# A change to a kernel

A Trainium2 kernel in raw Bass. Each change is traced through the code before it is run; then its result is given, and at the end why.

## The inputs

From the reference program:

~~~python
kernel_name = 'mk_decoder_postln_d2_seqx_r8_98fb0b'
~~~

The reference program's inputs, by name, type and shape:

~~~text
x: float32 [8, 128, 512]
ctx_4096: float32 [8, 128, 512]
mask_1x1xSxS2_ff0: float32 [1, 1, 128, 128]
L0_attn_w_down: float32 [128, 512]
L0_attn_b_down: float32 [128]
L0_attn_w_up: float32 [512, 128]
L0_attn_b_up: float32 [512]
L0_attn_gate1: float32 []
L0_attn_hy_in_w: float32 [552, 128]
L0_attn_hy_conv_w: float32 [288, 1, 7]
L0_attn_hy_conv_b: float32 [288]
L0_attn_hy_dt_bias: float32 [4]
L0_attn_hy_A_log: float32 [4]
L0_attn_hy_D: float32 [4]
L0_attn_hy_fcD_w: float32 [4, 256]
L0_attn_hy_norm_w: float32 [256]
L0_attn_hy_out_w: float32 [128, 256]
L0_xattn_Wq: float32 [1536, 512]
L0_xattn_Wk: float32 [384, 512]
L0_xattn_Wv: float32 [384, 512]
L0_xattn_Wo: float32 [512, 1536]
L0_ffn_gate_w: int32 [512, 1792]
L0_ffn_gate_z: int32 [4, 1792]
L0_ffn_gate_s: float32 [4, 1792]
L0_ffn_up_w: int32 [512, 1792]
L0_ffn_up_z: int32 [4, 1792]
L0_ffn_up_s: float32 [4, 1792]
L0_ffn_down_w: int32 [1792, 512]
L0_ffn_down_z: int32 [14, 512]
L0_ffn_down_s: float32 [14, 512]
L1_attn_w_qkv: float32 [1536, 512]
L1_attn_b_qkv: float32 [1536]
L1_attn_w_out: float32 [512, 512]
L1_attn_b_out: float32 [512]
L1_xattn_Wq: float32 [4096, 512]
L1_xattn_Wk: float32 [1024, 512]
L1_xattn_Wv: float32 [1024, 512]
L1_xattn_Wo: float32 [512, 4096]
L1_xattn_q_norm_w: float32 [128]
L1_xattn_k_norm_w: float32 [128]
L1_ffn_W: float32 [512, 512]
L1_ffn_b: float32 [512]
L1_ffn_A: float32 [8, 16, 512]
L1_ffn_B: float32 [8, 512, 16]
L1_ffn_router_W: float32 [8, 512]
L1_ffn_router_b: float32 [8]
~~~

## The kernel

This version passes the check below. Parts that the changes do not touch are left out, as marked.

~~~python
import itertools
import math
from contextlib import ExitStack
import numpy as np
import concourse.bass as bass
from concourse import mybir
from concourse.alu_op_type import AluOpType as ALU
FP32 = mybir.dt.float32
F32R = mybir.dt.float32r
INT32 = mybir.dt.int32
ACT = mybir.ActivationFunctionType
AX = mybir.AxisListType.X
P = 128
B, S, D = 8, 128, 512
KC = D // P
TOK = B * S
HALF = 512
# ... lines 18 to 22 left out
class Memory:
    def __init__(self, sb):
# ... lines 25 to 29 left out
        self.ident, self.ones = sb("ident", [P, P]), sb("ones", [P, P])
        self.minus_half = sb("minus_half", [P, 32])
        self.stats, self.meanvar = sb("stats", [P, B, 6]), sb("meanvar", [P, B, 2])
        self.var, self.rstd = sb("var", [P, B]), sb("rstd", [P, B])
        self.norm_bank = None
class Late:
    def __init__(self, sb):
        self.q_hi, self.q_lo = (sb("late_" + n, [P, 2, KC, D], F32R) for n in ("q_hi", "q_lo"))
        self.kv_hi, self.kv_lo = (sb("late_" + n, [P, 2, KC, 2 * P], F32R) for n in ("kv_hi", "kv_lo"))
        self.o_hi, self.o_lo = (sb("late_" + n, [P, 2, KC, D], F32R) for n in ("o_hi", "o_lo"))
        self.r_w, self.r_b = sb("late_r_w", [P, KC, B]), sb("late_r_b", [B, B])
        self.raw_o = sb("late_raw_o", [P, KC, D])
        self.bias = self.raw_o[:, 1, :]
class Chain:
    def __init__(self, eng, sem, per=0, turn=0):
        self.eng, self.sem, self.base, self.n, self.per = eng, sem, turn * per, 0, per
    def step(self, ins):
        self.n += 1
        ins.then_inc(self.sem, 1)
        self.eng.wait_ge(self.sem, self.base + self.n)
    def end(self):
        assert self.n == self.per, (self.n, self.per)
def first_q(m):
# ... lines 53 to 58 stand in the diff
    return pe.matmul(out, a_hi, b_lo, start=False, stop=last)
def norm_sems(sem, tag):
    return {n: sem(f"{tag}_{n}") for n in (
            "stats", "aggr", "var", "rstd", "x", "turned", "hi", "lo")}
def norm_vector(dve, m, s, transposed=True):
    for b in range(B):
        dve.bn_stats(m.stats[:, b, :], m.xtok[:, b, :]).then_inc(s["stats"], 1)
    dve.wait_ge(s["stats"], B)
    for b in range(B):
        dve.bn_aggr(m.meanvar[:, b, :], m.stats[:, b, :]).then_inc(s["aggr"], 1)
    dve.wait_ge(s["aggr"], B)
    dve.tensor_scalar(m.var[:, :], m.meanvar[:, :, 1], LN_EPS, None, ALU.add).then_inc(s["var"], 1)
    dve.wait_ge(s["rstd"], 1)
    for b in range(B + 2):
        if b < B:
            dve.tensor_scalar(m.xtok[:, b, :], m.xtok[:, b, :], m.meanvar[:, b, 0:1], m.rstd[:, b:b + 1],
                              ALU.subtract, ALU.mult).then_inc(s["x"], 1)
        if transposed and b >= 2:
            t = b - 2
# ... lines 78 to 83 left out
def norm_tensor(pe, m, s):
    for b in range(B):
# ... lines 86 to 88 left out
        for c in range(KC):
            last = pe.transpose(m.norm_bank[b % 2][:, c * P:(c + 1) * P], m.xtok[:, b, c * P:(c + 1) * P], m.ident[:, :])
# ... lines 91 to 99 left out
L = B
# ... lines 101 to 104 left out
def hydra_stage(nc, m, io, sem):
    with ExitStack() as ctx:
# ... lines 107 to 153 left out
        bank = [pb(f"bank{i}") for i in range(6)]
        skip_bank = pb("skip_bank", L * NH)
        ld = {n: sem("hy_ld_" + n) for n in ("x0", "x1", "gelu", "in", "conv", "small", "up", "ctx", "kv")}
        s = {n: sem("hy_" + n) for n in (
            "ident", "consts", "mid", "mid_act", "wconv", "w_out", "alpha", "alpha_exp", "a_exp", "na", "z_mm",
# ... lines 159 to 163 left out
        with nc.Block() as block:
            @block.sync
            def _(sp_):
# ... lines 167 to 186 left out
            def _(pool):
# ... lines 188 to 200 left out
                pool.memset(m.ident[:, :], 0.0).then_inc(s["ident"], 1)
                pool.wait_ge(s["ident"], 1)
                pool.affine_select(out=m.ident[:, :], in_=m.ident[:, :], compare_op=ALU.not_equal, fill=1.0, base=0,
                                   pattern=[[-1, P]], channel_multiplier=1).then_inc(s["ident"], 1)
# ... lines 205 to 216 left out
            def _(pe):
                def z_and_dt(i, t):
# ... lines 219 to 225 left out
                    pe.matmul(bank[t % 2][:, 0:ZDT], u[:, token(t)], w_zdt[:, :], start=True, stop=True).then_inc(s["z_mm"], 1)
                def conv(i, t):
# ... lines 228 to 231 left out
                    for k in range(first, TAPS):
                        last = pe.matmul(bank[2 + t % 4][:, 0:CONV], u[:, token(t - (TAPS - 1) + k)], w_conv[:, k, :],
                                         start=k == first, stop=k == TAPS - 1)
                    last.then_inc(s["c_mm"], 1)
                def turn_xs(i, t):
# ... lines 237 to 241 left out
                    for c in range(2):
                        last = pe.transpose(bank[t % 2][:, c * P:(c + 1) * P], xbc[:, t, c * P:(c + 1) * P], m.ident[:, :])
# ... lines 244 to 249 left out
                def mixed_sum(i, t):
# ... lines 251 to 254 left out
                    for src in SUMMED:
                        last = pe.matmul(bank[2 + t % 2][:, 0:DIN], m.ident[:, :], prod[n % PRODS][:, src, :], start=src == 0, stop=src == L - 1)
                    last.then_inc(s["y_mm"], 1)
                def turn_y(i, t):
# ... lines 259 to 262 left out
                    for c in range(2):
                        last = pe.transpose(bank[4 + t % 2][:, c * P:(c + 1) * P], yz[:, t % GATED, c * P:(c + 1) * P], m.ident[:, :])
                    last.then_inc(s["y_tr"], 1)
                def project_out(i, t):
                    n = L * i + t
                    pe.wait_ge(s["y_T"], n + 1)
                    if t >= 2:
                        pe.wait_ge(s["u"], n - 1)
                    for c in range(2):
                        last = pe.matmul(bank[t % 2][:, 0:DM], yT[:, t % 2, c, :], w_out[:, c, :], start=c == 0, stop=c == 1)
                    last.then_inc(s["o_mm"], 1)
                def turn_u(i, t):
                    n = L * i + t
                    pe.wait_ge(s["o_out"], n + 1)
                    pe.transpose(bank[t % 2][:, DM:2 * DM], u_tok[:, t % 2, :], m.ident[:, :]).then_inc(s["u_tr"], 1)
                pe.wait_ge(ld["gelu"], 32)
                for h in range(2):
                    pe.wait_ge(ld[f"x{h}"], 16)
                    for c in range(KC):
                        last = pe.matmul(bank[2 + h][:, :], w_down[:, c, :], xT0[:, c, h * HALF:(h + 1) * HALF],
                                         start=c == 0, stop=c == KC - 1)
# ... lines 284 to 289 stand in the diff
                    if i == 0:
                        pe.wait_ge(s["wconv"], 1)
                        pe.wait_ge(s["w_out"], 2)
                    for t in range(L):
                        conv(i, t)
                        if t >= 3:
                            turn_xs(i, t - 3)
                        if t >= 5:
                            skip(i, t - 5)
                    for t in range(L - 3, L):
# ... lines 300 to 310 stand in the diff
                            turn_u(i, t - 4)
                pe.wait_ge(ld["up"], 48)
                for b in range(B):
                    pe.wait_ge(s["mixed"], b // 4 + 1)
                    if b >= 2:
                        pe.wait_ge(s["resid"], b - 1)
                    pe.matmul(bank[2 + b % 2][:, :], hm[:, token(b)], w_up[:, :], start=True, stop=True).then_inc(s["up_mm"], 1)
            @block.scalar
            def _(act):
                def silu_xbc(i, t):
                    act.wait_ge(s["c_out"], L * i + t + 1)
                    act.activation(xbc[:, t, :], xbc[:, t, :], ACT.Silu).then_inc(s["xbc"], 1)
                def out_xsT(i, t):
                    act.wait_ge(s["xs_tr"], L * i + t + 1)
                    act.activation(xsT[:, :, token(t)], bank[t % 2][:, 0:DIN].rearrange("p (c n) -> p c n", c=2), ACT.Copy).then_inc(s["xs_T"], 1)
                def square(i, t):
                    n = L * i + t
                    act.wait_ge(s["yz"], n + 1)
                    if n:
                        act.wait_ge(s["ssq"], n)
                    act.activation(junk[:, :], yz[:, t % GATED, :], ACT.Square, accum_out=ssq[:, t:t + 1]).then_inc(s["ssq"], 1)
                def out_yT(i, t):
# ... lines 333 to 335 left out
                    act.activation(yT[:, t % 2, :, :], bank[4 + t % 2][:, 0:DIN].rearrange("p (c n) -> p c n", c=2), ACT.Copy).then_inc(s["y_T"], 1)
                def out_rows(i, t):
# ... lines 338 to 342 left out
                    act.activation(u_tok[:, t % 2, :], bank[t % 2][:, 0:DM], ACT.Copy, scale=rms[:, t:t + 1]).then_inc(s["o_out"], 1)
                def out_uT(i, t):
                    act.wait_ge(s["u_tr"], L * i + t + 1)
                    act.activation(uT[:, token(t)], bank[t % 2][:, DM:2 * DM], ACT.Copy).then_inc(s["u"], 1)
                for h in range(2):
                    act.wait_ge(s["mid"], h + 1)
                    act.activation(x_mid[:, h * HALF:(h + 1) * HALF], bank[2 + h][:, :], ACT.Gelu, bias=b_down[:, :]).then_inc(s["mid_act"], 1)
# ... lines 350 to 353 left out
                for i in range(LAYERS):
                    for t in range(L):
                        act.wait_ge(s["z_mm"], L * i + t + 1)
                        act.activation(z_act[:, t, :], bank[t % 2][:, 0:DIN], ACT.Silu)
                        act.activation(dt_raw[:, t, :, :].rearrange("p a h -> p (a h)"), bank[t % 2][:, DIN:ZDT], ACT.Copy).then_inc(s["z_out"], 1)
# ... lines 359 to 381 left out
            def _(dve):
                ch = Chain(dve, s["chain"])
                v, e, z, z2, q = sp[2], sp[1], sp[3], sp[4], sp[5]
                def conv_bias(i, t):
                    dve.wait_ge(s["c_mm"], L * i + t + 1)
                    dve.tensor_tensor(xbc[:, t, :], bank[2 + t % 4][:, 0:CONV], conv_b[:, :], ALU.add).then_inc(s["c_out"], 1)
# ... lines 388 to 453 left out
                def gated(i, t):
# ... lines 455 to 459 left out
                    dve.tensor_tensor(yz[:, t % GATED, :], bank[2 + t % 2][:, 0:DIN], z_act[:, t, :], ALU.mult).then_inc(s["yz"], 1)
# ... lines 461 to 512 left out
                for b in range(B):
                    dve.wait_ge(s["up_mm"], b + 1)
                    dve.tensor_tensor(m.xtok[:, b, :], m.xtok[:, b, :], bank[2 + b % 2][:, :], ALU.add).then_inc(s["resid"], 1)
def cross0_stage(nc, m, io, sem):
    G, HD, Q = 4, 96, 4
    ROW, BLOCKS = 32, 3
    FEATS = G * HD
    KEYS = 2 * P
    UNITS = Q * B
# ... lines 522 to 524 left out
    STEPS = UNITS + 4
    with ExitStack() as ctx:
# ... lines 527 to 539 left out
        kT = sb("kT", [P, BLOCKS, B, KEYS])
        v = sb("v", [P, B, 2, FEATS])
        qT = sb("qT", [P, 2, BLOCKS, 2 * P])
        prob = sb("prob", [P, 3, Q, KEYS])
        prT = sb("prT", [P, 2 * Q, P])
        peak, total, inv = (sb(n, [P, 3, Q]) for n in ("peak", "total", "inv"))
        score = pb("score", 4 * HALF)
        score4 = score[:, :].rearrange("p (r n) -> p r n", r=4)
        turn = pb("turn", 2 * HALF)
        pv, rows = pb("pv"), pb("rows")
        m.norm_bank = [pv, rows]
        s = {n: sem("xa0_" + n) for n in (
            "k_hi", "k_lo", "v_hi", "v_lo", "ld_q", "ld_o", "ld_next", "hi", "split_q", "split_o", "pre_mm", "pre_ev", "q_mm", "q",
            "score", "peak", "exp", "inv", "norm", "turn", "prT", "pv", "out_hi", "out_lo", "rows", "add")}
# ... lines 554 to 568 left out
        with nc.Block() as block_:
            @block_.sync
            def _(sp):
# ... lines 572 to 592 left out
            def _(pool):
# ... lines 594 to 623 left out
                for t in range(STEPS):
# ... lines 625 to 627 left out
                    if t < UNITS:
                        pool.wait_ge(s["inv"], t + 1)
                        pool.tensor_tensor(prob[:, t % 3, :, :], prob[:, t % 3, :, :], bc(inv[:, t % 3, :], 2, [P, Q, KEYS]),
# ... lines 631 to 638 left out
            def _(pe):
# ... lines 640 to 649 left out
                def queries(f, out):
                    p = f // 2
                    i, cols = p // 4, slice(p % 4 * 2 * P, (p % 4 + 1) * 2 * P)
                    if f % (2 * 4) == 0:
                        pe.wait_ge(s["split_q"], PIECES_Q * (i + 1))
                    hi, lo = wq(i)
                    for n, j in enumerate(wide_blocks(f)):
                        for c in range(KC):
                            last = three(pe, out[:, n * 2 * P:(n + 1) * 2 * P], block(hi, c, j), block(lo, c, j),
                                         m.xT_hi[:, c, cols], m.xT_lo[:, c, cols], c == 0, c == KC - 1)
                    return last.then_inc(s["q_mm"], 1)
                def turn_first(b):
                    pe.wait_ge(n0["x"], b + 1)
                    if b >= 2:
                        pe.wait_ge(n0["lo"], b - 1)
                    for c in range(KC):
                        last = pe.transpose(m.norm_bank[b % 2][:, c * P:(c + 1) * P], m.xtok[:, b, c * P:(c + 1) * P], m.ident[:, :])
                    last.then_inc(n0["turned"], 1)
                def item(n):
# ... lines 669 to 674 stand in the diff
                    if b >= B - 2:
                        turn_first(b - (B - 2))
                pe.wait_ge(s["k_lo"], KC)
                for n in range(2 * BLOCKS):
                    keys(item(B + n), m.cT_hi, m.cT_lo, n // 2, n % 2).then_inc(s["pre_mm"], 1)
                    turn_first(2 + n)
                for b in range(B):
                    pe.wait_ge(n0["lo"], b + 1)
                    values_of(item(CTX_ITEMS + b)[:, 0:FEATS], m.xT_hi, m.xT_lo, b).then_inc(s["pre_mm"], 1)
                for n in range(2 * BLOCKS):
                    keys(item(CTX_ITEMS + B + n), m.xT_hi, m.xT_lo, n // 2, n % 2).then_inc(s["pre_mm"], 1)
                for f in range(3):
                    queries(f, item(2 * CTX_ITEMS + f))
                def scores(u):
                    i, b = u // B, u % B
                    p = u // 2
                    if u == 0:
                        pe.wait_ge(s["pre_ev"], 2 * CTX_ITEMS)
                    pe.wait_ge(s["q"], 2 * p + 2 if u >= 2 else 3)
                    if u:
                        pe.wait_ge(s["exp"], u)
                    for j in range(BLOCKS):
                        for r in range(G):
                            part = slice(r * ROW, (r + 1) * ROW)
                            last = pe.matmul(score4[:, r, 0:KEYS], qT[part, p % 2, j, (u % 2) * P:(u % 2 + 1) * P], kT[part, j, b, :],
                                             start=j == 0, stop=j == BLOCKS - 1)
                    last.then_inc(s["score"], 1)
                def turned(u):
                    pe.wait_ge(s["norm"], u + 1)
                    if u:
                        pe.wait_ge(s["prT"], u)
                    for r in range(G):
                        for k in range(2):
                            n = 2 * r + k
                            last = pe.transpose(turn[:, n * P:(n + 1) * P], prob[:, u % 3, r, k * P:(k + 1) * P], m.ident[:, :])
                    last.then_inc(s["turn"], 1)
                def values(u):
                    b = u % B
                    pe.wait_ge(s["prT"], u + 1)
# ... lines 714 to 717 left out
                    for j in range(BLOCKS):
                        for k in range(2):
                            for r in range(G):
                                f = r * HD + j * ROW
                                last = pe.matmul(pv[r * ROW:(r + 1) * ROW, j * P:(j + 1) * P], v[:, b, k, f:f + ROW], prT[:, 2 * r + k, :],
                                                 start=k == 0, stop=k == 1)
                    last.then_inc(s["pv"], 1)
                def out_rows(u):
                    i = u // B
                    pe.wait_ge(s["out_lo"], u + 1)
                    pe.wait_ge(s["q"], min(u + 6, FILLS))
                    if u % B == 0:
                        pe.wait_ge(s["split_o"], PIECES_O * (i + 1))
                    if u:
                        pe.wait_ge(s["add"], u)
                    hi, lo = wo(i)
                    for j in range(BLOCKS):
                        cols = slice(j * P, (j + 1) * P)
                        last = three(pe, rows[:, :], out_hi[:, u % 2, cols], out_lo[:, u % 2, cols], hi[:, j, :], lo[:, j, :],
                                     j == 0, j == BLOCKS - 1)
                    last.then_inc(s["rows"], 1)
                def turn_batch(b):
                    u = UNITS - B + b
# ... lines 741 to 750 stand in the diff
                    if 0 <= t - 3 < UNITS:
                        out_rows(t - 3)
                    if 0 <= t - 2 < UNITS:
                        values(t - 2)
                    if t + 3 < FILLS:
                        if t >= 3:
                            pe.wait_ge(s["add"], t - 2)
                        elif t:
                            pe.wait_ge(s["q"], t + 3)
                        else:
                            pe.wait_ge(n0["lo"], B)
                        queries(t + 3, rows[:, :])
            @block_.scalar
            def _(act):
                def evac(n):
                    if n < 2 * CTX_ITEMS:
                        act.wait_ge(s["pre_mm"], n + 1)
                    else:
                        act.wait_ge(s["q_mm"], n - 2 * CTX_ITEMS + 1)
                    return score4[:, n % 4, :]
# ... lines 771 to 800 left out
                for t in range(STEPS):
                    u = t - 2
                    if 0 <= u < UNITS:
                        act.wait_ge(s["turn"], u + 1)
                        if u:
                            act.wait_ge(s["pv"], u)
                        act.activation(prT[:, :, :].rearrange("p h n -> p (h n)"), turn[:, :], ACT.Copy).then_inc(s["prT"], 1)
                    u = t - 4
                    if UNITS - B <= u < UNITS:
                        batch_high(act, m, n1, u % B, pv[:, :])
                    if t < UNITS:
                        act.wait_ge(s["peak"], t + 1)
                        if t >= 3:
                            act.wait_ge(s["turn"], t - 2)
                        for r in range(G):
                            last = act.activation(prob[:, t % 3, r, :], score4[:, r, 0:KEYS], ACT.Exp, bias=peak[:, t % 3, r:r + 1],
                                                  accum_out=total[:, t % 3, r:r + 1])
                        last.then_inc(s["exp"], 1)
                    u = t - 2
                    if 0 <= u < UNITS:
                        act.wait_ge(s["pv"], u + 1)
                        if u >= 2:
                            act.wait_ge(s["rows"], u - 1)
                        act.activation(out_hi[:, u % 2, :], pv[:, 0:BLOCKS * P], ACT.Copy).then_inc(s["out_hi"], 1)
# ... lines 825 to 829 left out
            def _(dve):
# ... lines 831 to 837 left out
                for t in range(STEPS):
                    if t < UNITS:
                        dve.wait_ge(s["score"], t + 1)
                        if t >= 3:
                            dve.wait_ge(s["exp"], t - 2)
                        dve.tensor_reduce(peak[:, t % 3, :], score4[:, :, 0:KEYS], AX, ALU.max, negate=True).then_inc(s["peak"], 1)
                    u = t - 4
                    if UNITS - B <= u < UNITS:
                        batch_low(dve, m, n1, u % B, pv[:, :])
# ... lines 847 to 856 left out
                    if t < UNITS:
                        dve.wait_ge(s["exp"], t + 1)
# ... lines 859 to 862 left out
                    if 0 <= u < UNITS:
# ... lines 864 to 866 left out
                        dve.tensor_tensor(out_lo[:, u % 2, :], pv[:, 0:BLOCKS * P], raw(out_hi[:, u % 2, :]), ALU.subtract).then_inc(s["out_lo"], 1)
# ... lines 868 to 870 left out
def cross1_stage(nc, m, io, sem):
    G, HD, Q = 8, 128, 4
    UNITS = G * B
    QW, KW = Q * HD, 2 * HD
    PIECES_Q, PIECES_KV, PIECES_O = 4, 2, 4
    STEPS = UNITS + 4
    with ExitStack() as ctx:
# ... lines 878 to 893 left out
        qp, kvp, qt, kt, score, turn, mixed, rows = (pb(n) for n in ("qp", "kvp", "qt", "kt", "score", "turn", "mixed", "rows"))
        s = {n: sem("xa1_" + n) for n in (
            "ld_q", "ld_kv", "ld_o", "ld_c", "kv0_hi", "q0_hi", "kv0_lo", "q0_lo", "hi", "split_q", "split_kv", "split_o",
            "nw", "kv_mm", "q_mm", "ksq", "v", "v_lo", "sq", "ssq", "ms", "rs", "qn", "kn", "qk_turn", "kT", "qT", "score", "masked",
            "peak", "exp", "inv", "norm", "turn", "prT", "pr_lo", "pv", "out_hi", "out_lo", "rows", "add")}
        n4 = norm_sems(sem, "n4")
        with nc.Block() as block:
            @block.sync
            def _(sp):
# ... lines 903 to 936 left out
            def _(pool):
# ... lines 938 to 968 left out
                for t in range(STEPS):
# ... lines 970 to 992 left out
            def _(pe):
# ... lines 994 to 1007 left out
                def project_q(u):
# ... lines 1009 to 1014 left out
                    for c in range(KC):
                        if u == 0 and c % 2 == 0:
                            pe.wait_ge(s["q0_lo"], c // 2 + 1)
                        last = three(pe, qp[:, :], m.xT_hi[:, c, cols], m.xT_lo[:, c, cols],
                                     q_hi[:, g % 2, c, :], q_lo[:, g % 2, c, :], c == 0, c == KC - 1)
                    last.then_inc(s["q_mm"], 1)
                def turn_qk(u):
# ... lines 1022 to 1027 left out
                    pe.transpose(kt[:, 0:P], kn[:, :], m.ident[:, :])
                    for h in range(Q):
                        last = pe.transpose(qt[:, h * P:(h + 1) * P], qn[:, h, :], m.ident[:, :])
# ... lines 1031 to 1038 left out
                def turned(u):
# ... lines 1040 to 1042 left out
                    for h in range(Q):
                        last = pe.transpose(turn[:, h * P:(h + 1) * P], prob[:, u % 2, h, :], m.ident[:, :])
                    last.then_inc(s["turn"], 1)
                def values(u):
# ... lines 1047 to 1049 left out
                        pe.wait_ge(s["out_lo"], u)
                    three(pe, mixed[:, :], v_hi[:, u % 3, :], v_lo[:, u % 3, :], pr_hi[:, :, :].rearrange("p h n -> p (h n)"),
                          pr_lo[:, :, :].rearrange("p h n -> p (h n)"), True, True).then_inc(s["pv"], 1)
                def out_rows(u):
                    g = u // B
                    pe.wait_ge(s["out_lo"], u + 1)
                    if u % B == 0:
                        pe.wait_ge(s["split_o"], PIECES_O * (g + 1))
                    if u:
                        pe.wait_ge(s["add"], u)
                    for h in range(Q):
                        last = three(pe, rows[:, :], out_hi[:, u % 2, h, :], out_lo[:, u % 2, h, :],
                                     o_hi[:, g % 2, h, :], o_lo[:, g % 2, h, :], h == 0, h == Q - 1)
                    last.then_inc(s["rows"], 1)
                def turn_batch(u):
                    if u < UNITS - B:
                        return
                    if u == UNITS - B:
                        pe.wait_ge(s["kT"], u + 4)
                    else:
# ... lines 1070 to 1077 stand in the diff
                    if t >= 1:
                        scores(t - 1)
                    if t >= 2:
                        values(t - 2)
                    if t >= 4:
# ... lines 1083 to 1100 stand in the diff
                act.activation(kv_hi[:, 0, :, :], raw_kv[:, :, :], ACT.Copy).then_inc(s["kv0_hi"], 1)
                for i in range(2):
                    act.activation(q_hi[:, 0, 2 * i:2 * i + 2, :], raw_q[:, 2 * i:2 * i + 2, :], ACT.Copy).then_inc(s["q0_hi"], 1)
                act.wait_ge(s["nw"], 1)
                for t in range(STEPS):
                    u = t - 1
                    if 0 <= u < UNITS:
                        act.wait_ge(s["qk_turn"], u + 1)
                        if u:
                            act.wait_ge(s["score"], u)
                        act.activation(kT[:, :], kt[:, 0:P], ACT.Copy, scale=nw2[:, :]).then_inc(s["kT"], 1)
                        act.activation(qT[:, :, :].rearrange("p h n -> p (h n)"), qt[:, :], ACT.Copy).then_inc(s["qT"], 1)
                    if t < UNITS:
                        act.wait_ge(s["kv_mm"], t + 1)
                        if t:
                            act.wait_ge(s["ksq"], t)
                            act.wait_ge(s["ms"], t)
                        act.activation(kn[:, :], kvp[:, 0:HD], ACT.Square, accum_out=ssq[:, Q:Q + 1]).then_inc(s["ksq"], 1)
                        if t >= 3:
                            act.wait_ge(s["pv"], t - 2)
                        act.activation(v_hi[:, t % 3, :], kvp[:, HD:KW], ACT.Copy).then_inc(s["v"], 1)
                    u = t - 2
                    if 0 <= u < UNITS:
                        act.wait_ge(s["turn"], u + 1)
                        if u:
                            act.wait_ge(s["pv"], u)
                        act.activation(pr_hi[:, :, :].rearrange("p h n -> p (h n)"), turn[:, :], ACT.Copy).then_inc(s["prT"], 1)
                    if t < UNITS:
# ... lines 1129 to 1131 left out
                        act.activation(qn[:, :, :].rearrange("p h n -> p (h n)"), qp[:, :], ACT.Square).then_inc(s["sq"], 1)
# ... lines 1133 to 1136 left out
                    if 0 <= u < UNITS:
                        act.wait_ge(s["pv"], u + 1)
# ... lines 1139 to 1142 left out
                    if 0 <= u < UNITS:
# ... lines 1144 to 1147 left out
                        last.then_inc(s["exp"], 1)
            @block.vector
            def _(dve):
# ... lines 1151 to 1158 left out
                for t in range(STEPS):
                    u = t - 2
                    if 0 <= u < UNITS:
                        dve.wait_ge(s["exp"], u + 1)
# ... lines 1163 to 1176 left out
                    if t < UNITS:
                        dve.wait_ge(s["v"], t + 1)
                        if t >= 3:
                            dve.wait_ge(s["pv"], t - 2)
                        dve.tensor_tensor(v_lo[:, t % 3, :], kvp[:, HD:KW], raw(v_hi[:, t % 3, :]), ALU.subtract).then_inc(s["v_lo"], 1)
                    u = t - 2
                    if 0 <= u < UNITS:
                        dve.wait_ge(s["prT"], u + 1)
                        if u:
                            dve.wait_ge(s["pv"], u)
                        dve.tensor_tensor(pr_lo[:, :, :].rearrange("p h n -> p (h n)"), turn[:, :],
# ... lines 1188 to 1199 left out
                    if 0 <= u < UNITS:
                        dve.wait_ge(s["score"], u + 1)
                        if u >= 2:
                            dve.wait_ge(s["turn"], u - 1)
# ... lines 1204 to 1206 left out
                        if u >= 2:
                            dve.wait_ge(s["exp"], u - 1)
# ... lines 1209 to 1212 left out
                    if t < UNITS:
# ... lines 1214 to 1217 left out
                        dve.tensor_tensor(qn[:, :, :], qp[:, :].rearrange("p (h n) -> p h n", h=Q), bc(rs[:, 0:Q], 2, [P, Q, HD]),
# ... lines 1219 to 1244 left out
def ffn0_stage(nc, m, io, sem):
    UNITS = len(TABLE)
    RING = 6
# ... lines 1248 to 1251 left out
    with ExitStack() as ctx:
# ... lines 1253 to 1266 left out
        ring = [pb(f"ring{i}") for i in range(RING)]
        rows = [pb(f"rows{i}") for i in range(2)]
        s = {n: sem("ff_" + n) for n in (
            "ld_even", "ld_odd", "ld_dn", "ld_next", "w_first", "w", "sT_mm", "sT", "grp", "ca", "cd", "sum", "silu", "h", "h_hi", "h_lo",
# ... lines 1271 to 1280 left out
        def by_act(q):
            return 3 * (q // 8) + q % 8 // 2 + 1
# ... lines 1283 to 1286 left out
        with nc.Block() as block:
            @block.sync
            def _(sp):
# ... lines 1290 to 1311 left out
            def _(pool):
# ... lines 1313 to 1350 left out
            def _(pe):
                def group(n, i):
# ... lines 1353 to 1356 left out
                    if q >= RING:
                        if (q - RING) % 8 in (0, 2, 4):
                            pe.wait_ge(s["ca"], by_act(q - RING))
                        else:
                            pe.wait_ge(s["cd"], by_dve(q - RING))
                    elif q == RING - 1:
                        pe.wait_ge(s["sT"], 1)
                    f = slice(k % MT * P, (k % MT + 1) * P)
                    bank = ring[q % RING]
                    pe.matmul(bank[:, :], w[:, T % 3, c, a, f], m.xT_hi[:, c, cols], start=True, stop=False)
                    pe.matmul(bank[:, :], w[:, T % 3, c, a, f], m.xT_lo[:, c, cols], start=False, stop=True).then_inc(s["grp"], 1)
                def out_rows(r):
                    hb, i = r // 4, r % 4
                    p = hb // 2
                    tiles = min(GROUP, TILES - GROUP * p)
                    pe.wait_ge(s["dn_lo"], GROUP * p + tiles)
                    pe.wait_ge(s["h_lo"], first_unit[hb + 1])
                    if r >= 2:
                        pe.wait_ge(s["add"], r - 1)
                    for k in range(tiles):
                        last = three(pe, rows[r % 2][:, :], h_hi[:, hb % 2, k, i * P:(i + 1) * P], h_lo[:, hb % 2, k, i * P:(i + 1) * P],
                                     dn_hi[:, p % 2, k, :], dn_lo[:, p % 2, k, :], k == 0, k == tiles - 1)
                    last.then_inc(s["rows"], 1)
                def turn(b):
                    if b == 0:
                        pe.wait_ge(s["cd"], 5 * UNITS)
                        pe.wait_ge(s["ca"], 3 * UNITS)
                    if b >= BANK:
                        pe.wait_ge(n2["lo"], b - BANK + 1)
# ... lines 1386 to 1391 stand in the diff
                        pe.wait_ge(s["w_first"], KC)
                    elif hb % 2 == 0 and k % MT == 0:
                        pe.wait_ge(s["w"], KC * (hb + k // MT))
                    for i in range(4):
                        group(n, i)
                    for r in mid.get(n, ()):
                        out_rows(r)
                    for i in range(4, 8):
# ... lines 1400 to 1409 stand in the diff
                def part(n, i):
                    act.wait_ge(s["grp"], 8 * n + i + 1)
                    act.activation(acc[:, n % SETS, i // 2, :], ring[(8 * n + i) % RING][:, :], ACT.Copy, scale=column(n, i)).then_inc(s["ca"], 1)
                def high(n):
                    hb, k = TABLE[n]
                    act.wait_ge(s["h"], n + 1)
                    if hb >= 2:
                        act.wait_ge(s["rows"], 4 * (hb - 1))
                    act.activation(h_hi[:, hb % 2, k, :], acc[:, n % SETS, 2, :], ACT.Copy).then_inc(s["h_hi"], 1)
                def down_high(T):
                    p = T // 2
                    if p >= 2:
                        act.wait_ge(s["rows"], 8 * (p - 1))
                    for k in range(MT):
                        act.wait_ge(s["dn_w"], MT * T + k + 1)
                        act.activation(dn_hi[:, p % 2, MT * (T % 2) + k, :], dn_w[:, k, :], ACT.Copy).then_inc(s["dn_hi"], 1)
                act.wait_ge(s["sT_mm"], 1)
                act.activation(sT[:, :, :, :].rearrange("p a c t -> p (a c t)"), ring[RING - 1][:, 0:2 * KC * TILES], ACT.Copy).then_inc(s["sT"], 1)
                act.wait_ge(s["sT"], 1)
# ... lines 1429 to 1442 left out
                for b in range(B):
                    batch_high(act, m, n2, b, ring[b % BANK][:, :])
            @block.vector
            def _(dve):
                def part(n, i):
# ... lines 1448 to 1451 left out
                    else:
                        dve.wait_ge(s["ca"], by_act(8 * n + i - 1))
                    dve.scalar_tensor_tensor(acc[:, n % SETS, slot, :], ring[(8 * n + i) % RING][:, :], column(n, i), acc[:, n % SETS, slot, :],
# ... lines 1455 to 1497 left out
                for b in range(B):
# ... lines 1499 to 1504 left out
                    if b >= 3:
                        batch_low(dve, m, n2, b - 3, ring[(b - 3) % BANK][:, :])
                batch_scale(dve, m, n2, B - 1)
                for b in range(B - 3, B):
                    batch_low(dve, m, n2, b, ring[b % BANK][:, :])
AH = 32
AD = D // AH
HC = P // AD
AC = AH // HC
# ... lines 1514 to 1526 left out
def batch_turn(pe, m, s, b, bank):
    pe.wait_ge(s["x"], b + 1)
    for c in range(KC):
        last = pe.transpose(bank[:, c * P:(c + 1) * P], m.xtok[:, b, c * P:(c + 1) * P], m.ident[:, :])
    last.then_inc(s["turned"], 1)
def batch_high(act, m, s, b, bank):
    act.wait_ge(s["turned"], b + 1)
    act.activation(m.xT_hi[:, :, b * P:(b + 1) * P], bank.rearrange("p (c n) -> p c n", c=KC), ACT.Copy).then_inc(s["hi"], 1)
def batch_low(dve, m, s, b, bank):
    dve.wait_ge(s["hi"], b + 1)
    dve.tensor_tensor(m.xT_lo[:, :, b * P:(b + 1) * P], bank.rearrange("p (c n) -> p c n", c=KC),
                      raw(m.xT_hi[:, :, b * P:(b + 1) * P]), ALU.subtract).then_inc(s["lo"], 1)
def self_stage(nc, m, io, sem):
    UNITS = B * AC
    PAIR = 2 * P
    ROW = 32
    PADDED = AH * ROW
    STEPS = 4 * (B - 1) + 12
    SMALL = 1
    with ExitStack() as ctx:
# ... lines 1547 to 1556 left out
        prT = work[:, :].rearrange("p (a h n) -> p a h n", a=2, h=HC)
        KEYS = AC * 2 * PAIR
        kv = sb("kv", [P, 2, KEYS + 2 * PADDED])
        k_own = kv[:, :, 0:KEYS].rearrange("p a (c n s) -> p a c n s", c=AC, n=2)
        v_pad = kv[:, :, KEYS:KEYS + 2 * PADDED].rearrange("p a (i x) -> p a i x", i=2)
        raw_o = kv[:, 1, 0:KC * D].rearrange("p (c n) -> p c n", c=KC)
        raw_c = kv[:, 0, :].rearrange("p (c n) -> p c n", c=KC)
        qT = sb("qT", [P, 2, AC, PAIR])
# ... lines 1565 to 1572 left out
        score4 = score[:, :].rearrange("p (j n) -> p j n", j=4)
        turn = pb("turn", HC * S)
        pv = pb("pv")
        proj = pb("proj")
        s = {n: sem("sa_" + n) for n in (
            "ld_v", "ld_o", "ld_small", "ld_alibi", "ld_c", "ld_next", "bias_mm", "bias", "q_hi", "q_lo", "k_hi", "k_lo", "v_hi", "v_lo",
            "o_hi", "o_lo", "par", "kb", "zeros", "res", "proj", "q", "qk", "vt", "score", "masked", "peak", "exp", "inv", "norm", "turn", "prT", "pv", "oT_hi", "oT_lo", "rows", "add", "c_hi", "c_lo")}
        n3 = norm_sems(sem, "n3")
        def pair_qk(pe, p, c, q_out, k_out, first=None):
            cols = slice(p * PAIR, (p + 1) * PAIR)
# ... lines 1583 to 1607 left out
        with nc.Block() as block:
            @block.sync
            def _(sp):
# ... lines 1611 to 1622 left out
                sp.wait_ge(s["pv"], UNITS - 2 * AC)
                sp.dma_start(raw_c[:, 2:4, :], ctxT[:, 2:4, :]).then_inc(s["ld_c"], 16)
                sp.wait_ge(s["turn"], UNITS)
# ... lines 1626 to 1628 left out
            def _(pool):
                zeros = kv[:, :, KEYS:KEYS + 2 * PADDED].rearrange("p a (y x) -> p a y x", x=2 * ROW)
# ... lines 1631 to 1635 left out
                for t in range(STEPS):
# ... lines 1637 to 1649 left out
            def _(pe):
                def scores(u):
# ... lines 1652 to 1656 left out
                    for j in range(4):
                        rows = slice(ROW * j, ROW * (j + 1))
                        last = pe.matmul(score4[:, j, 0:PAIR].rearrange("p (n k) -> p n k", n=2),
# ... lines 1660 to 1662 left out
                def turned(u):
                    pe.wait_ge(s["norm"], u + 1)
                    if u:
                        pe.wait_ge(s["prT"], u)
                    for h in range(HC):
                        last = pe.transpose(turn[:, h * P:(h + 1) * P], prob[:, u % 3, h, :], m.ident[:, :])
                    last.then_inc(s["turn"], 1)
                def values(u):
                    b, c = u // AC, u % AC
                    pe.wait_ge(s["prT"], u + 1)
                    pe.wait_ge(s["vt"], b + 1)
                    if u:
                        pe.wait_ge(s["oT_lo"], u)
                    if u >= 8:
                        pe.wait_ge(n3["lo"], (u - 4) // 4)
                    for n in range(2):
                        for j in range(4):
                            h = c * HC + 2 * j + n
                            last = pe.matmul(pv[ROW * j:ROW * (j + 1), 0:P],
                                             v_pad[:, b // 2 % 2, b % 2, h * ROW:(h + 1) * ROW],
                                             prT[:, u % 2, 2 * j + n, :], start=n == 0, stop=n == 1)
                    last.then_inc(s["pv"], 1)
                def out_rows(b):
                    pe.wait_ge(s["oT_lo"], AC * (b + 1))
                    pe.wait_ge(s["o_lo"], 1)
                    for c in range(AC):
                        last = three(pe, proj[:, :], oT_hi[:, b % 2, c, :], oT_lo[:, b % 2, c, :], wo_hi[:, c, :], wo_lo[:, c, :],
# ... lines 1690 to 1695 stand in the diff
                    pe.wait_ge(s["q"], c + 1)
                    pair_qk(pe, 0, c, None, score4[:, c, 0:PAIR], s["k_lo"] if c == 0 else None).then_inc(s["proj"], 1)
                pe.wait_ge(s["v_lo"], 1)
                for i in range(2):
                    batch_v(pe, i, turn[:, i * HALF:(i + 1) * HALF]).then_inc(s["proj"], 1)
                pe.wait_ge(s["qk"], AC)
                pe.wait_ge(s["zeros"], 2)
                for t in range(STEPS):
                    k, p = t % 8, t // 8 + 1
# ... lines 1705 to 1716 stand in the diff
                            pe.wait_ge(s["add"], (t - 8) // 4 + 1)
                        elif k == 4:
                            pe.wait_ge(s["vt"], 2 * p + 1)
                        elif k in (1, 5):
                            pe.wait_ge(s["qk"], 4 * p + c)
                        pair_qk(pe, p, c, proj[:, 0:PAIR], proj[:, PAIR:HALF]).then_inc(s["proj"], 1)
                    if fill and k in (2, 6):
                        pe.wait_ge(s["qk"], 4 * p + (2 if k == 2 else 4))
                        batch_v(pe, 2 * p + (k == 6), proj[:, :]).then_inc(s["proj"], 1)
                    if t >= 7 and k in (3, 7) and (t - 7) // 4 < B:
                        if fill:
                            pe.wait_ge(s["vt"], 2 * p + (1 if k == 3 else 2))
# ... lines 1729 to 1734 stand in the diff
            @block.scalar
            def _(act):
                act.wait_ge(s["bias_mm"], 1)
                act.activation(bias[:, :, :].rearrange("p n c -> p (n c)"), proj[:, 0:3 * AC], ACT.Copy).then_inc(s["bias"], 1)
                for k in range(KC):
                    act.activation(w_hi[:, k, 0:D], raw_q[:, k, :], ACT.Copy).then_inc(s["q_hi"], 1)
                for k in range(KC):
                    act.activation(w_hi[:, k, D:2 * D], raw_k[:, k, :], ACT.Copy).then_inc(s["k_hi"], 1)
                act.wait_ge(s["kb"], 1)
                for c in range(AC):
                    act.wait_ge(s["proj"], c + 1)
                    evac_q(act, 0, c, score4[:, c, 0:PAIR]).then_inc(s["q"], 1)
                for c in range(AC):
                    act.wait_ge(s["proj"], AC + c + 1)
                    evac_k(act, 0, c, score4[:, c, 0:PAIR])
                act.wait_ge(s["ld_o"], 16)
                act.activation(wo_hi[:, :, :], raw_o, ACT.Copy).then_inc(s["o_hi"], 1)
                for i in range(2):
                    act.wait_ge(s["proj"], 2 * AC + i + 1)
                    evac_v(act, i, turn[:, i * HALF:(i + 1) * HALF])
                def evac(t):
# ... lines 1756 to 1759 left out
                    if k in (0, 1, 4, 5):
# ... lines 1761 to 1766 left out
                        evac_q(act, p, c, proj[:, 0:PAIR])
                        evac_k(act, p, c, proj[:, PAIR:HALF])
                    elif k in (2, 6):
                        act.wait_ge(s["proj"], n + 1)
                        if p >= 2:
                            act.wait_ge(s["pv"], 8 * (p - 2) + 4 * (1 + (k == 6)))
                        evac_v(act, 2 * p + (k == 6), proj[:, :])
                for t in range(STEPS):
                    if t >= 11 and (t - 11) % 4 == 0:
                        batch_high(act, m, n3, (t - 11) // 4, pv[:, :])
# ... lines 1777 to 1779 left out
                    if 0 <= u < UNITS:
                        act.wait_ge(s["turn"], u + 1)
                        if u >= 2:
                            act.wait_ge(s["pv"], u - 1)
                        act.activation(prT[:, u % 2, :, :].rearrange("p h n -> p (h n)"), turn[:, :], ACT.Copy).then_inc(s["prT"], 1)
                    u = t - 3
                    if 0 <= u < UNITS:
                        b, c = u // AC, u % AC
                        act.wait_ge(s["pv"], u + 1)
                        if b >= 2:
                            act.wait_ge(s["rows"], b - 1)
                        act.activation(oT_hi[:, b % 2, c, :], pv[:, 0:P], ACT.Identity,
                                       bias=bias[:, 2, c:c + 1]).then_inc(s["oT_hi"], 1)
                    if t < UNITS:
# ... lines 1794 to 1797 left out
                        last.then_inc(s["exp"], 1)
            @block.vector
            def _(dve):
# ... lines 1801 to 1815 left out
                for t in range(STEPS):
                    b = (t - 8) // 4
                    joins = t >= 8 and (t - 8) % 4 == 0 and b < B
                    if t >= 11 and (t - 11) % 4 == 0:
                        batch_low(dve, m, n3, (t - 11) // 4, pv[:, :])
# ... lines 1821 to 1824 left out
                    if t < UNITS:
                        dve.wait_ge(s["score"], t + 1)
                        if t >= 3:
                            dve.wait_ge(s["turn"], t - 2)
                        c = t % AC
                        dve.scalar_tensor_tensor(prob[:, t % 3, :, :].rearrange("p (j n) k -> p j (n k)", n=2), score4[:, :, 0:PAIR],
# ... lines 1831 to 1835 left out
                    if 0 <= u < UNITS:
                        dve.wait_ge(s["exp"], u + 1)
                        dve.reciprocal(inv[:, u % 3, :], total[:, u % 3, :]).then_inc(s["inv"], 1)
                    u = t - 3
                    if 0 <= u < UNITS:
                        b_, c = u // AC, u % AC
                        dve.wait_ge(s["oT_hi"], u + 1)
                        dve.scalar_tensor_tensor(oT_lo[:, b_ % 2, c, :], pv[:, 0:P], bias[:, 2, c:c + 1],
# ... lines 1844 to 1857 left out
def lora_stage(nc, m, io, sem):
    with ExitStack() as ctx:
# ... lines 1860 to 1874 left out
        rows = [pb(f"rows{i}") for i in range(BANKS)]
        small, turned = pb("small"), pb("turned")
        s = {n: sem("lo_" + n) for n in (
            "chain", "q", "logits", "lg", "exp", "wide", "wide_T", "route", "low", "t", "t_hi", "t_lo", "res", "rows", "add", "stored")}
        n5 = norm_sems(sem, "n5")
        with nc.Block() as block:
            @block.sync
            def _(sp):
# ... lines 1883 to 1887 left out
            def _(pool):
# ... lines 1889 to 1893 left out
            def _(pe):
# ... lines 1895 to 1914 left out
                pe.matmul(turned[:, 0:B], wide[:, :, :].rearrange("b e r -> b (e r)"), m.ident[0:B, 0:B], start=True, stop=True).then_inc(s["wide_T"], 1)
# ... lines 1916 to 1920 left out
            def _(act):
                act.wait_ge(s["lg"], 1)
                act.activation(pr[:, :], lg[:, :], ACT.Exp, bias=pk[:, :], accum_out=tot[:, :]).then_inc(s["exp"], 1)
# ... lines 1924 to 1928 left out
            def _(dve):
# ... lines 1930 to 1938 left out
                dve.wait_ge(s["exp"], 1)
# ... lines 1940 to 1989 left out
def kernel(**inputs):
# ... lines 1991 to 1995 left out
    host = {
# ... lines 1997 to 2004 left out
        **{f"{w}_{x}": a[f"L0_ffn_{w}_{x}"] for w in ("gate", "up", "down") for x in "wzs"},
# ... lines 2006 to 2022 left out
~~~

## The check

Each version is built for the chip and then run in the instruction-level simulator with its race detector on. The run must end, and the outputs must be finite and agree with the reference within bounds. A version can fail by a data race, a semaphore race, a deadlock, NaN or inf, wrong values, a read of memory that it has not written, or a refusal by the build. The simulator fills memory that was never written with NaN and refuses most reads of bytes that still belong to an earlier tile. The race detector takes semaphore waits and drains, with what follows from them, as order. Queue order serves between TensorE's matmuls and transposes, except in the row-tile case below; on another engine it does not order a compute instruction's write after an earlier compute instruction's read, whatever the distance. It also counts as data races, when nothing orders them, two engines on one PSUM bank and 32-partition quadrant, reads included; two matmuls from different row tiles of one tiling mode into one bank and quadrant; and two Pool instructions in which different Q7 cores both read or both write the same 16 partitions, the cores being counted from each operand's start partition. A wait on an engine's compute instruction covers its earlier compute instructions. Most reads of SBUF or PSUM bytes last written under another tensor's name are refused, padding included.

## Change 1, to the kernel above

~~~diff
--- before.py
+++ after.py
@@ -53,6 +53,9 @@
     return m.pre[:, 0:KC * D].rearrange("p (c n) -> p c n", c=KC)
 def first_kv(m):
     return m.pre[:, KC * (TOK - 2 * P):KC * TOK].rearrange("p (c n) -> p c n", c=KC)
+def idle_products(pe, m, out, n):
+    for _ in range(n):
+        pe.matmul(out, m.ident[:, :], m.ident[:, :], start=True, stop=True)
 def three(pe, out, a_hi, a_lo, b_hi, b_lo, first, last):
     pe.matmul(out, a_hi, b_hi, start=first, stop=False)
     pe.matmul(out, a_lo, b_hi, start=False, stop=False)
@@ -284,6 +287,7 @@
                     last.then_inc(s["mid"], 1)
                 pe.wait_ge(ld["in"], 48)
                 pe.wait_ge(s["ident"], 2)
+                idle_products(pe, m, bank[0][:, 0:P], 9)
                 for i in range(LAYERS):
                     for t in range(L):
                         z_and_dt(i, t)
@@ -300,11 +304,14 @@
                         turn_xs(i, t)
                     for t in range(L - 5, L):
                         skip(i, t)
+                    idle_products(pe, m, bank[5][:, 0:P], 10)
                     for t in range(L + 4):
                         if t < L:
                             mixed_sum(i, t)
                         if 1 <= t < L + 1:
                             turn_y(i, t - 1)
+                        if L <= t < L + 3:
+                            idle_products(pe, m, bank[2][:, 0:P], 2)
                         if 3 <= t < L + 3:
                             project_out(i, t - 3)
                         if t >= 4:
@@ -669,6 +676,7 @@
                     if n >= 4:
                         pe.wait_ge(s["pre_ev"], n - 3)
                     return score4[:, n % 4, :]
+                idle_products(pe, m, turn[:, 0:P], 9)
                 pe.wait_ge(s["v_lo"], 1)
                 for b in range(B):
                     values_of(item(b)[:, 0:FEATS], m.cT_hi, m.cT_lo, b).then_inc(s["pre_mm"], 1)
@@ -741,10 +749,15 @@
                     pe.wait_ge(s["out_lo"], min(u + 2, UNITS))
                     batch_turn(pe, m, n1, b, pv[:, :])
                 for t in range(STEPS):
+                    if t == 1:
+                        idle_products(pe, m, turn[:, 0:P], 5)
                     if t < UNITS:
                         scores(t)
                     if 0 <= t - 2 < UNITS:
                         turned(t - 2)
+                    if t >= UNITS:
+                        pe.wait_ge(s["exp"], UNITS)
+                        idle_products(pe, m, score4[:, 0, 0:P], (6, 1, 5, 10)[t - UNITS])
                     u = t - 4
                     if UNITS - B <= u < UNITS:
                         turn_batch(u % B)
@@ -1070,8 +1083,11 @@
                         pe.wait_ge(s["kT"], min(u + 4, UNITS))
                         pe.wait_ge(n4["lo"], u - (UNITS - B))
                     batch_turn(pe, m, n4, u % B, kt[:, :])
+                idle_products(pe, m, rows[:, 0:P], 5)
                 for t in range(UNITS):
                     project_kv(t)
+                    if t == 2:
+                        idle_products(pe, m, rows[:, 0:P], 20)
                     if t >= 2:
                         turned(t - 2)
                     project_q(t)
@@ -1083,18 +1099,23 @@
                         turn_batch(t - 4)
                     if t >= 3:
                         out_rows(t - 3)
+                    if t < 3:
+                        idle_products(pe, m, rows[:, 0:P], (12, 9, 6)[t])
                     turn_qk(t)
                 scores(UNITS - 1)
                 out_rows(UNITS - 3)
                 turned(UNITS - 2)
                 turn_batch(UNITS - 4)
                 values(UNITS - 2)
+                idle_products(pe, m, qp[:, 0:P], 9)
                 out_rows(UNITS - 2)
                 turned(UNITS - 1)
                 turn_batch(UNITS - 3)
                 values(UNITS - 1)
+                idle_products(pe, m, qp[:, 0:P], 6)
                 out_rows(UNITS - 1)
                 turn_batch(UNITS - 2)
+                idle_products(pe, m, qp[:, 0:P], 14)
                 turn_batch(UNITS - 1)
             @block.scalar
             def _(act):
@@ -1386,6 +1407,7 @@
                     batch_turn(pe, m, n2, b, ring[b % BANK][:, :])
                 pe.transpose(ring[RING - 1][:, 0:2 * KC * TILES], m.scales[0:2 * KC * TILES, :],
                              m.ident[0:2 * KC * TILES, 0:2 * KC * TILES]).then_inc(s["sT_mm"], 1)
+                idle_products(pe, m, ring[RING - 2][:, 0:P], 7)
                 for n in range(UNITS):
                     hb, k = TABLE[n]
                     if n == 0:
@@ -1400,10 +1422,13 @@
                         group(n, i)
                     for r in end.get(n, ()):
                         out_rows(r)
+                pe.wait_ge(s["ca"], by_act(8 * (UNITS - 1) + 2))
+                idle_products(pe, m, ring[(8 * (UNITS - 1) + 2) % RING][:, 0:P], 12)
                 for b in range(4):
                     turn(b)
                     out_rows(28 + b)
                 for b in range(4, B):
+                    idle_products(pe, m, ring[RING - 1][:, 0:P], (0, 5, 7, 1)[b - 4])
                     turn(b)
             @block.scalar
             def _(act):
@@ -1690,6 +1715,7 @@
                                      c == 0, c == AC - 1)
                     last.then_inc(s["rows"], 1)
                 pe.transpose(proj[:, 0:3 * AC], m.scales[0:3 * AC, :], m.ident[0:3 * AC, 0:3 * AC]).then_inc(s["bias_mm"], 1)
+                idle_products(pe, m, pv[:, 0:P], 5)
                 for c in range(AC):
                     pair_qk(pe, 0, c, score4[:, c, 0:PAIR], None, s["q_lo"] if c == 0 else None).then_inc(s["proj"], 1)
                 for c in range(AC):
@@ -1705,12 +1731,17 @@
                     fill = p < B // 2
                     if t < UNITS:
                         scores(t)
+                    if t == 3 or 25 <= t < STEPS - 5:
+                        pe.wait_ge(s["prT"], min(t - 2, UNITS))
+                        idle_products(pe, m, turn[:, 0:P], 5)
                     if 0 <= t - 2 < UNITS:
                         if t == 2:
                             pe.wait_ge(s["vt"], 2)
                         turned(t - 2)
                     if 0 <= t - 3 < UNITS:
                         values(t - 3)
+                    if t == 1:
+                        idle_products(pe, m, pv[:, 0:P], 10)
                     if fill and k in (0, 1, 4, 5):
                         c = {0: 0, 1: 1, 4: 2, 5: 3}[k]
                         if k == 0 and t >= 8 or k == 4 and t >= 8:
@@ -1729,6 +1760,9 @@
                         else:
                             pe.wait_ge(s["add"], (t - 7) // 4)
                         out_rows((t - 7) // 4)
+                    if t == STEPS - 2:
+                        pe.wait_ge(s["prT"], UNITS)
+                        idle_products(pe, m, turn[:, 0:P], 10)
                     if t >= 10 and (t - 10) % 4 == 0:
                         pe.wait_ge(s["oT_lo"], min(t - 2, UNITS))
                         batch_turn(pe, m, n3, (t - 10) // 4, pv[:, :])
~~~

### Trace

1. Hunks in order.
- A helper `idle_products` issues n matmuls ident × ident, `start=True, stop=True`, with no semaphore.
- Hydra: bank[0] ×9 before the layers, bank[5] ×10 before the mixing loop, bank[2] ×2 at t=8..10.
- cross0: turn ×9 before the values; turn ×5 at t=1; for t≥32 a wait on `exp`, then score4 row 0.
- cross1: rows ×5 before the loop, ×20 at t=2 and (12,9,6) at t<3; qp ×9, ×6, ×14 in the tail.
- ffn0: ring[4] ×7, a wait on `ca` with one ring bank ×12, then ring[5] by (0,5,7,1).
- self: pv ×5, turn ×5 at t=3 and t=25..34 behind a wait on `prT`, pv ×10 at t=1, turn ×10 at t=38 behind a wait.

2. The operand form. ident is [128,128] FP32 in SBUF and the output is 128 fp32 columns, 512 bytes in one bank. The Trainium skill's PSUM page limits one matmul output to a bank and lets TensorE write fp32 there, so the form is legal. `first_mm` clears has_written over the whole bank and its quadrants, so an open accumulation group in the same bank would be damaged. Every insertion must fall between groups, with no other engine still reading that bank.

3. Who writes ident? Pool writes it twice; `pe.wait_ge(s["ident"], 2)` stands directly above the first call. Later stages already use it for transposes. Nothing is read unwritten.

4. Hydra bank[0]. PE's printed body before the call writes only `bank[2 + h]`. The first z_and_dt overwrites bank[0] with start=True. TensorE writes land in issue order, so this closes.

5. Hydra bank[5]. Conv(7) goes to 2+7%4=5 and DVE reads it in `conv_bias`, incrementing `c_out`. ACT's `silu_xbc` waits for that before incrementing `xbc`. turn_xs(7), issued earlier on PE, transposes xbc[:,7], which is produced after conv_bias(7). Its wait line is left out, but its operand needs the result. In layer 2 the other reader is out_yT(7) on bank[5], covered by project_out(7)'s `pe.wait_ge(s["y_T"], n + 1)`. The next write there, turn_y(1), is a transpose on the same engine.

6. Hydra bank[2], trips t=8,9,10. mixed_sum(6) wrote bank[2]; gated(6) on DVE reads it. At t=8 turn_y(7) comes first and transposes yz of token 7, made by gated(7). DVE's `yz` increments cover earlier instructions, so gated(6) is done. mixed_sum(7) used bank[3]. Do the later trips touch an open group? project_out uses banks 0 and 1, and each of its groups is complete at the insertion. The next layer's conv(0), or the up projection, starts bank[2] afresh.

7. cross0 turn. At entry and at t=1 nothing but the fillers has written turn: its first transpose is turned(0) at t=2, and ACT reads only after `turn` ≥1. The printed items use score4, and turn_first uses pv and rows. Harmless.

8. cross0 tail, t=32..35: the tuple index runs 0..3, with STEPS=36. The bank of score4 row 0 is read by DVE's max and ACT's Exp. ACT increments `exp` to 32 only after unit 31's four Exps, and those waited for `peak` 32. Both readers are finished. Could the wait hang? ACT's Exp(31) sits in its t=31 trip after batch_high(27%8=3), which needs turn_batch(3), issued by PE at t=31, before this wait. It also needs `turn` ≥29 and `peak` 32; score(31) was issued at t=31. DVE takes the peak before its own batch_low. No cycle appears. Scores use 32-row tiles and the filler the full array; the score4 writes of the last unit are in any case complete by the `exp` wait.

9. cross1 rows. The trips t=0,1,2 and the opening five precede out_rows(0) at t=3, the first product whose `rows` increment lets DVE read. The cross1 lines 994 to 1007 are left out, so another early use of rows cannot be ruled out by print. At t=2 the ×20 and ×6 both still precede t=3.

10. cross1 qp. The last writer is project_q(31). Readers are ACT's Square and DVE's qn multiplication. turn_qk(31), ahead of the tail on PE, transposes qn, which DVE makes from qp with rs, and rs comes from the squares. So both reads precede the filler. The wait line in turn_qk is left out; the data dependence carries it. The tail's out_rows use rows, turn_batch uses kt and values use mixed: no open group lies in qp.

11. ffn0 start: ring[4] has no earlier writer, and q=4 <RING overwrites it. ring[5] holds the transpose that ACT reads for sT, a different bank, untouched here.

12. ffn0 end. q0=8(U−1)+2, by_act(q0)=3(U−1)+1+1=3U−1. ACT's increments for i=0,2,4 of the last unit are 3U−2, 3U−1, 3U, so the wait covers the read of q0. Does a later group reuse that bank? q0+6=8U is past the last group, 8U−1. So its last reader is exactly this one. The wait is weaker than turn(0)'s `3 * UNITS`, with no PE work that ACT needs in between; no new hang.

13. ffn0 ring[5] at b=5,6,7. turn(0) has waited for all of ca and cd, so old readers are gone. Would turn(b) use ring[5]? It uses `b % BANK`, and BANK's definition is left out. ring has six banks, and the code writes BANK separately from RING, which suggests fewer than six; with 5 or less ring[5] stays free. Were it 6, batch_low of b=5 would race. This is the least visible point. out_rows uses rows banks.

14. self. UNITS=32, STEPS=40. pv ×5 and ×10 at t=1 precede values(0) at t=3, and proj holds the bias transpose. At t=3 the wait is prT≥1 and the last transpose in turn was unit 0. At t=25: prT≥23, last unit 22. At t=34: prT≥32, last unit 31. Each is the ACT read of the latest unit. evac_v's earlier reads closed with `vt` ≥2 at t=2.

15. Do those waits hang? turned(t−2) already waits for prT t−2 in the same trip, and at t=34 values(31) waits for prT 32. Nothing PE issues between is needed. t=38 repeats a satisfied count.

16. Weighing: all fillers lie outside open groups and add no increments, so counts and values stay as before. The riskiest printed access is score4 in the cross0 tail, closed by `pe.wait_ge(s["exp"], UNITS)`. The remaining doubts are the value of BANK and the left-out cross1 lines, both unseen. The forecast is a pass.

Verdict before the run: it passes the check (chance of passing: 88 in 100).

### Result

The version passed the check. It also gave the right result on a Trainium2 chip.

## Why change 1 passed

A near version failed with a data race:

~~~text
PsumBankConflict: PSUM bank conflict (core 0): DVE READ(xa0_score) and the earlier PE WRITE(xa0_score) both use PSUM bank 0, partitions 0-31, and nothing orders them: the earlier instruction is PE instruction #847 and engine DVE is only synchronized with PE instructions through #832.
Prior Instruction I-2232 :  PE Matmult out=[dt.float32@xa0_score_set+256:[[2048, 128], [1, 128]]] in=[dt.float32@ident_set:[[128, 128], [1, 128]], dt.float32@ident_set:[[128, 128], [1, 128]]] start_tensor_calc=True stop_tensor_calc=True tile_size=(128, 128) tile_position=(0, 0) 
[cut]
~~~

From that version to this one:

~~~diff
--- before.py
+++ after.py
@@ -677,5 +677,4 @@
                         pe.wait_ge(s["pre_ev"], n - 3)
                     return score4[:, n % 4, :]
-                spare = score4[:, 0, KEYS:KEYS + P]
                 idle_products(pe, m, turn[:, 0:P], 9)
                 pe.wait_ge(s["v_lo"], 1)
@@ -752,5 +751,5 @@
                 for t in range(STEPS):
                     if t == 1:
-                        idle_products(pe, m, spare, 5)
+                        idle_products(pe, m, turn[:, 0:P], 5)
                     if t < UNITS:
                         scores(t)
@@ -758,5 +757,6 @@
                         turned(t - 2)
                     if t >= UNITS:
-                        idle_products(pe, m, spare, (6, 1, 5, 10)[t - UNITS])
+                        pe.wait_ge(s["exp"], UNITS)
+                        idle_products(pe, m, score4[:, 0, 0:P], (6, 1, 5, 10)[t - UNITS])
                     u = t - 4
                     if UNITS - B <= u < UNITS:
@@ -1733,5 +1733,6 @@
                         scores(t)
                     if t == 3 or 25 <= t < STEPS - 5:
-                        idle_products(pe, m, score4[:, 0, PAIR:PAIR + P], 5)
+                        pe.wait_ge(s["prT"], min(t - 2, UNITS))
+                        idle_products(pe, m, turn[:, 0:P], 5)
                     if 0 <= t - 2 < UNITS:
                         if t == 2:
@@ -1761,5 +1762,6 @@
                         out_rows((t - 7) // 4)
                     if t == STEPS - 2:
-                        idle_products(pe, m, score4[:, 0, PAIR:PAIR + P], 10)
+                        pe.wait_ge(s["prT"], UNITS)
+                        idle_products(pe, m, turn[:, 0:P], 10)
                     if t >= 10 and (t - 10) % 4 == 0:
                         pe.wait_ge(s["oT_lo"], min(t - 2, UNITS))
~~~

A filler carries no semaphore, so it is safe only in a bank that no other engine can still be reading. The easiest place to break is the bank of `score4[:, 0, ...]` in cross0. DVE reads it in `tensor_reduce` after `score`, and ACT reads it in the `Exp` of row 0 (each row of `score4` fills its own bank). `scores(u)` is protected by `pe.wait_ge(s["exp"], u)`, but a filler placed before it is not.

The near version used `spare = score4[:, 0, KEYS:KEYS + P]`. Its columns from 256 match `xa0_score_set+256`. They are disjoint from the scores but lie in the same bank, and the rule (check text, message, PSUM page) goes by bank and quadrant. PE instruction #847 is 15 past #832. That likely fits `t == 1`, where the fill query lies between. At t=32, 53 products and transposes (8 + 4 + 9 + 24 at t=31, then 8) stand between `scores(31)` and the first tail filler, so the tail is unlikely as the named pair.

The passing version moves the `t == 1` filler to `turn`, which stays unread until `turned(0)`. For `t >= UNITS` it waits on `pe.wait_ge(s["exp"], UNITS)`. That count comes after the last `Exp`, which itself waited for the last `peak`, so both readers are finished. The old tail placement had no such wait, and its filler at t=32 looks equally exposed (not run by itself); from t=33 on, the wait for `norm` 32 in `turned(31)` already covers both readers.

The trace in hindsight. The forecast was right. Step 8 decided the tail and step 7 the `t == 1` filler.

One count in step 8 is too low: "It also needs `turn` ≥29". That is the Exp's own wait, but in the same ACT trip the copy of unit 29 waits for `turn` ≥30. `turned(29)` is issued at t=31, before the new wait, so there is still no cycle.

Steps 5, 9 and 10 rested on left-out lines (the wait in `turn_xs`, the cross1 lines 994 to 1007, the wait in `turn_qk`). Step 13 guessed `BANK`. With `BANK` 6, the filler before `turn(6)` would have raced with readers of `ring[5]`, so the pass rules that out and settles the other doubts for this check. The chip result was right too.

To carry over. When adding dummy matmuls without semaphores, check the target's whole PSUM bank and quadrants for readers on other engines at that point in the queue. Unused columns of a bank in use give no protection; a wait on the last reader, or a bank not yet in use, does.
